# A change to a kernel

A Trainium2 kernel in raw Bass. Each change is traced through the code before it is run; then its result is given, and at the end why.

## The inputs

From the reference program:

~~~python
kernel_name = 'mk_seq_preln_d1_jaxref_r8_426b5c'
~~~

The reference program's inputs, by name, type and shape:

~~~text
L0_attn_x: float32 [4, 1024, 128]
L0_attn_Wq: float32 [128, 768]
L0_attn_Wk: float32 [128, 768]
L0_attn_Wv: float32 [128, 192]
L0_attn_Wb: float32 [128, 6]
L0_attn_Wa: float32 [128, 6]
L0_attn_A_log: float32 [6]
L0_attn_dt_bias: float32 [6]
L0_attn_conv_q: float32 [768, 4]
L0_attn_conv_k: float32 [768, 4]
L0_attn_conv_v: float32 [192, 4]
L0_attn_Wg: float32 [128, 192]
L0_attn_norm_w: float32 [32]
L0_attn_Wo: float32 [192, 128]
L0_ffn_Wqkv: float32 [6, 128, 3072]
L0_ffn_q_scale: float32 [6, 64]
L0_ffn_k_scale: float32 [6, 64]
L0_ffn_Wo: float32 [6, 1024, 128]
L0_ffn_ln_g: float32 [6, 128]
L0_ffn_ln_b: float32 [6, 128]
L0_ffn_W1: float32 [6, 128, 682]
L0_ffn_b1: float32 [6, 682]
L0_ffn_W2: float32 [6, 341, 128]
L0_ffn_b2: float32 [6, 128]
~~~

## The kernel

This version passes the check below. Parts that the changes do not touch are left out, as marked.

~~~python
from contextlib import ExitStack
import numpy as np
import concourse.bass as bass
from concourse import mybir
ALU = mybir.AluOpType
ACT = mybir.ActivationFunctionType
AX = mybir.AxisListType
F32 = mybir.dt.float32
BF16 = mybir.dt.bfloat16
P = 128
NB = 4
L = 1024
NT = L // P
C = NB * P
EPS = 1e-5
H1, DV, KS = 6, 32, 4
VD = H1 * DV
NQK = 2 * H1
NCH = NQK + 2
GW = VD + 2 * H1
LEVELS = 7
ATANH_TERMS = 9
PRE = 4
DEPTH, HEADS, DH, WIN = 6, 16, 64, 32
INNER = HEADS * DH
NP2 = HEADS // 2
FF = 341
FC = 3
FROWS = [P, P, FF - 2 * P]
KX = WIN + P
NW = P // WIN
QK_SCALE = 8.0
MASKED = -1e30
LN_EXP = "natural_log_exp_and_others"
LN_SHIFT = 20
W_Q, W_K, W_V = 0, INNER, 2 * INNER
W_S = 3 * INNER
W_1 = W_S + 4 * DH
W_O = W_1 + 2 * FF
W_2 = W_O + NP2 * P
W_VEC = W_2 + FC * P
V_G, V_B, V_A, V_GATE, V_B2 = 0, 1, 2, 5, 8
WCOLS = W_VEC + 9
HU, UP = HEADS // 2, NP2 // 2
UNITS = 2 * NT
DV1 = DH + 2
ROTS = 6
NIT = UNITS * UP
FIRST, LAST = -4, NIT + 8
VDMA = 16 * NB * 2 * NW
M_ID, M_LE, M_GT, M_MEAN, M_ONES, M_HEADS, M_OFF = 0, 1, 2, 3, 4, 5, 6
NM = M_OFF + 2 * LEVELS
def linker(eng, sem):
    count = [0]
    def link(ins):
        count[0] += 1
        ins.then_inc(sem, 1)
        eng.wait_ge(sem, count[0])
    return link
def over_batches(ap, n=NB):
    return ap.unsqueeze(1).to_broadcast([ap.shape[0], n, ap.shape[1]])
def along(ap, m):
    return ap.unsqueeze(2).to_broadcast([ap.shape[0], ap.shape[1], m])
def blocks(ap, n=NB):
    return ap.rearrange("p (b n) -> p b n", b=n)
def build(nc, x, w1, conv, wo1, rows1, masks, key_mask, rot, weights, out, x1_dram):
    with ExitStack() as whole:
        def names(*words):
            return [whole.enter_context(nc.semaphore(w)) for w in words]
        def sbuf(ctx, name, shape, dt=F32):
            return ctx.enter_context(nc.sbuf_tensor(name, shape, dt))
        banks = whole.enter_context(nc.psum_tensor("banks", [P, 8, 512], F32))
# ... lines 73 to 79 left out
        def c(i):
            return cst[:, i:i + 1]
# ... lines 82 to 93 left out
        def sb(name, shape, dt=F32):
            return sbuf(ctx, name, shape, dt)
# ... lines 96 to 159 left out
            def _(sp):
                for dst, src in ((w[:], w1), (cw[:], conv), (wo[:], wo1), (msk[:], masks),
                                 (rows[:], rows1.partition_broadcast(P))):
                    sp.dma_start(dst, src).then_inc(load_done, 16)
                sp.wait_ge(load_done, 5 * 16)
# ... lines 165 to 179 left out
            def _(a):
                a.wait_ge(load_done, 5 * 16)
                a.wait_ge(init_done, 1)
                a.activation(neg_a[:], rows[:, 0:H1], ACT.Exp).then_inc(init_done, 1)
                a.wait_ge(init_done, 3)
# ... lines 185 to 188 left out
                def _(sp):
                    sp.dma_start(xin[:], x[:, bass.ds(t * P, P), :].rearrange("b p d -> p b d"))\
                        .then_inc(x_loaded, 16)
                    sp.wait_ge(x_loaded, 16)
                    sp.wait_ge(x1_ready, 1)
                    sp.dma_start(x1_dram[:, :, bass.ds(t * P, P)], blocks(x1[:])).then_inc(x1_stored, 16)
                    sp.wait_ge(x1_stored, 16)
# ... lines 196 to 224 left out
                    def norms(chunks):
                        for n in chunks:
                            pe.wait_ge(sq_ready, n + 1)
                            if n >= 2:
                                pe.wait_ge(ln_done, n - 1)
                            pe.matmul(p[n % 2], ones, sq[:, n % 2, :], start=True, stop=True)\
                                .then_inc(ss_ready, 1)
                    def decay(h):
                        pe.wait_ge(gm_ready, h + 1)
                        if h:
                            pe.wait_ge(pm_ready, h)
                        for b in range(NB):
                            s = slice(b * P, (b + 1) * P)
                            pe.matmul(p[6][:, s], gm[:, h % 2, b, :], le, start=True, stop=True)
                            last = pe.matmul(p[7][:, s], le, gm[:, h % 2, b, :], start=True, stop=True)
                        last.then_inc(decay_ready, 1)
                    def products(h):
                        pe.wait_ge(decay_exp, h + 1)
                        for b in range(NB):
                            s = slice(b * P, (b + 1) * P)
                            k_b, q_b = act_qkv[:, H1 + h, s], act_qkv[:, h, s]
                            pe.matmul(p[6][:, s], k_b, k_b, start=True, stop=True)
                            last = pe.matmul(p[7][:, s], k_b, q_b, start=True, stop=True)
                        last.then_inc(kk_ready, 1)
                    def turn_a(h):
                        pe.wait_ge(a_ready, h + 1)
                        pe.wait_ge(pm_ready, h - h % 2 + 2)
                        for b in range(NB):
                            last = pe.transpose(p[6 + h % 2][:, b * P:(b + 1) * P], am[:, h % 2, b, :], ident)
                        last.then_inc(a_turned, 1)
                    def turn_k(h):
                        pe.wait_ge(at_ready, h + 1)
                        for b in range(NB):
                            last = pe.transpose(p[6 + h % 2][:, b * P:(b + 1) * P],
                                                act_qkv[:, H1 + h, b * P:(b + 1) * P], ident)
                        last.then_inc(ktok_ready, 1)
# ... lines 261 to 358 left out
                    def rstd(n, bank_of_var):
                        a.wait_ge(xc_ready, n)
                        a.activation(sq[:, 0, :], xc[:], ACT.Square).then_inc(lnsq_ready, 1)
                        a.wait_ge(var_ready, n)
                        link(a.activation(lg[:, 0, :], bank_of_var, ACT.Ln, bias=c(C_EPS)))
                        a.activation(rs[:, 0, :], lg[:, 0, :], ACT.Exp, scale=-0.5).then_inc(rstd_ready, 1)
                        a.wait_ge(rstd_ready, n)
# ... lines 366 to 369 left out
                    def take(n):
                        m = P if n < NCH - 1 else VD - P
                        a.wait_ge(proj_ready, n + 1)
                        if n >= PRE:
                            a.wait_ge(conv_ready, n - PRE + 1)
                            a.wait_ge(tail_kept, n - PRE + 1)
                        a.activation(pre[0:m, n % PRE, :, KS - 1:], blocks(p[n % 4][0:m, :]), ACT.Copy)\
                            .then_inc(pre_ready, 1)
                    def last_tap(n):
                        m = P if n < NCH - 1 else VD - P
                        if n >= PRE:
                            a.wait_ge(silu_ready, n - PRE + 1)
                        a.activation(cv[0:m, n % PRE, :], p[n % 4][0:m, :], ACT.Copy,
                                     scale=cw[0:m, n, KS - 1:KS]).then_inc(tap_ready, 1)
                    def silu(n):
                        a.wait_ge(conv_ready, n + 1)
                        a.activation(act_qkv[:, n, :], cv[:, n % PRE, :], ACT.Silu).then_inc(silu_ready, 1)
# ... lines 387 to 403 left out
                    def decays(h):
                        a.wait_ge(decay_ready, h + 1)
                        if h >= 2:
                            a.wait_ge(pm_ready, h - 1)
                        a.activation(gat[:, h % 2, :, :], blocks(p[6]), ACT.Exp)
                        a.activation(gam[:, h % 2, :, :], blocks(p[7]), ACT.Exp).then_inc(decay_exp, 1)
                    def take_at(h):
                        a.wait_ge(a_turned, h + 1)
                        if h >= 2:
                            a.wait_ge(ao_ready, (h // 2) * 2 * (LEVELS - 1))
                        a.activation(at[:, h % 2, :, :], blocks(p[6 + h % 2]), ACT.Copy).then_inc(at_ready, 1)
                    def take_kt(h):
                        a.wait_ge(ktok_ready, h + 1)
                        a.activation(kt[:, h % 2, :, :], blocks(p[6 + h % 2]), ACT.Copy).then_inc(kt_ready, 1)
# ... lines 418 to 500 left out
                    def done(ins, sem, n):
                        ins.then_inc(sem, 1)
                        v.wait_ge(sem, n)
                    def layer_norm(n, src, bank_of_mean, dst):
                        v.wait_ge(mean_ready, n)
                        ins = v.tensor_tensor(xc[:], src, bank_of_mean, ALU.subtract)
                        ins.then_inc(xc_ready, 1)
                        v.wait_ge(xc_ready, n)
                        v.wait_ge(rstd_ready, n)
                        ins = v.tensor_tensor(dst, blocks(xc[:]), blocks(rs[:, 0, :]), ALU.mult)
                        ins.then_inc(xn_ready, 1)
                        v.wait_ge(xn_ready, n)
                    layer_norm(1, xt[:], p[1], blocks(xn[:]))
                    def tap_count(n, tap):
                        return n // 2 * 2 * (KS - 2) + 2 * tap + n % 2 + 1
# ... lines 516 to 559 left out
                    def masked_decay(h):
                        if h >= 2:
                            v.wait_ge(decay_ready, h - 1)
                        for b in range(NB):
                            ins = v.tensor_scalar(gm[:, h % 2, b, :], gt, t24[:, 0, b, h:h + 1], None, ALU.mult)
                        ins.then_inc(gm_ready, 1)
# ... lines 566 to 588 left out
                    def first_t(h):
                        x = h % 2
                        v.wait_ge(a_ready, h + 1)
                        link(v.tensor_tensor(tmp[:, x, :, :], am[:, x, :, :], over_batches(msk[:, M_OFF, :]),
                                             ALU.mult))
                        if h >= 2:
                            v.wait_ge(p1_ready, h // 2 * 2 * (LEVELS - 1) - 1 + x)
                        link(v.tensor_tensor(tr[:, x, :, :], over_batches(ident), tmp[:, x, :, :], ALU.subtract))
                    def first_tt(h):
                        x = h % 2
                        v.wait_ge(at_ready, h + 1)
                        link(v.tensor_tensor(tmp[:, x, :, :], at[:, x, :, :],
                                             over_batches(msk[:, M_OFF + LEVELS, :]), ALU.mult))
                        v.tensor_tensor(tt[:, x, :, :], over_batches(ident), tmp[:, x, :, :], ALU.subtract)\
                            .then_inc(t_ready, 1)
# ... lines 604 to 663 left out
                    done(v.tensor_reduce(om[:, 0, :], osq[:].rearrange(flat, h=H1), AX.X, ALU.add), om_ready, 1)
                    link(v.tensor_tensor(sg[:].rearrange(flat, h=H1), sg[:].rearrange(flat, h=H1),
                                         over_batches(rows[:, 2 * H1:2 * H1 + DV], NB * H1), ALU.mult))
                    v.wait_ge(ostd_ready, 1)
                    link(v.tensor_tensor(o[:].rearrange(flat, h=H1), o[:].rearrange(flat, h=H1),
                                         along(om[:, 2, :], DV), ALU.mult))
                    done(v.tensor_tensor(o[:], o[:], sg[:], ALU.mult), on_ready, 1)
                    v.wait_ge(wo_ready, 1)
                    done(v.tensor_tensor(x1[:], p[2], xt[:], ALU.add), x1_ready, 1)
                    layer_norm(2, x1[:], p[3], y[:, :, bass.ds(t * P + 1, P)])
            nc.all_engine_barrier(sems_to_clear=range(first, x1_stored.num + 1))
def ffn_products(g):
    if g < 8:
        return ()
    return {2: ("mean",), 3: ("var",), 4: tuple(("gate", i) for i in range(FC)),
            5: tuple(("lin", i) for i in range(FC)), 6: ("down",)}.get(g % 8, ())
def turns(g):
    U = (g + 4) // 4
    if U >= UNITS:
        return (None,) * 4
    return ((None,) * 4, (None, None, None, ("k", U, 0)), (("k", U, 1), ("k", U, 2), None, ("k", U, 3)),
            tuple(("q", U, b) for b in range(NB)))[g % 4]
def local_layers(nc, sbuf, names, p, banks, y, msk, ident, c, cols, key_mask, rot, weights):
    C_EPS, C_ZERO, C_NORM, C_NSC = cols
    mean_m = msk[:, M_MEAN, :]
    out_bank, turn_bank = p[3], p[2]
    sc = banks[:, 4:6, 0:NB * 2 * WIN]
    sc_in = sc.rearrange("p h (b n) -> p h b n", b=NB)
    pv = banks[:, 6:8, 0:NB * DV1].rearrange("p h (b n) -> p h b n", b=NB)
    with ExitStack() as ctx:
        def sb(name, shape, dt=F32):
            return sbuf(ctx, name, shape, dt)
        w = sb("w2s", [P, WCOLS])
        base = sb("base", [P, NT, 4, DH])
        tabs = sb("tabs", [P, NT, 4, DH])
        kmask = sb("kmask", [P, NT, 2 * WIN], BF16)
        idb = sb("idb", [P, P], BF16)
        kx = sb("kx", [P, NP2, NB, KX])
        qt = sb("qt", [P, NP2, C])
        v_tok = sb("v_tok", [P, NB, HU, DV1])
        v2 = sb("v2", [P, 2, NB, NW, UP * DV1])
        xs = sb("xs", [P, 2, C])
        sq = sb("sq2", [P, 2, C])
        prod = sb("prod", [P, 2, 2, HU, DH])
        turn = sb("turn", [P, ROTS, HU, DH])
        ss = sb("ss", [P, 2, NB, HU])
        lns = sb("lns", [P, NB, HU])
        rs = sb("rs2", [P, 2, NB, HU])
        e = sb("e", [P, 2, NB, 2, 2 * WIN])
        pt = sb("pt", [P, 2, C])
        att = sb("att", [P, 2, NB, 2, DH])
        ot = sb("ot2", [P, 3, C])
        mx = sb("mx", [P, 2, NB])
        rc = sb("rc", [P, 2, NB])
        y1 = sb("y1", [P, NB, 1 + P])
        xf = sb("xf", [P, C])
        xc = sb("xc2", [P, C])
        hid = msk[:, M_OFF:M_OFF + FC * NB, :].rearrange("p (i b) n -> p i (b n)", b=NB)
        w_init, w_loaded, next_loaded, init_ready = names("w_init", "w_loaded", "next_loaded", "init_ready")
        (tab_ready, xs_ready, a_done, a_free0, a_free1, sq_done, red_done, ln_done, stat_done,
         add_done, rot_done, t_done, t_taken, kept, vd0, vd1, v_moved, scores_ready, max_done,
         sub_done, exp_done, pv_done, rc_done, att_done, o_done, res_done, xf_ready, sq1_ready,
         lnv_done, rstd_ready, xn_ready, carry_done, xm_done) = names(
            "tab2_ready", "xs2_ready", "a_done", "a_free0", "a_free1", "sq2_done", "red_done", "ln2_done",
            "stat_done", "add_done", "rot_done", "t_done", "t_taken", "kept", "vd0", "vd1", "v_moved",
            "scores_ready", "max_done", "sub_done", "exp_done", "pv_done", "rc_done", "att_done",
            "o2_done", "res_done", "xf_ready", "sq1_ready", "lnv_done", "rstd2_ready", "xn2_ready",
            "carry_done", "xm_done")
        a_free, vd = (a_free0, a_free1), (vd0, vd1)
        def vec(i, n=P):
            return w[0:n, W_VEC + i:W_VEC + i + 1]
        a_use, t_use = {}, {}
        for g in range(FIRST, LAST):
            for n in range(2):
                if g + 4 < NIT:
                    a_use["x", g, n] = len(a_use)
            for name in ffn_products(g):
                a_use["c", g // 8 - 1, name] = len(a_use)
            if g + 4 < NIT:
                a_use["x", g, 2] = len(a_use)
            order = turns(g)
            if 0 <= g - 1 < NIT:
                t_use["att", g - 1] = len(t_use)
            if order[0]:
                t_use[order[0]] = len(t_use)
            if 0 <= g < NIT:
                t_use["p", g] = len(t_use)
            for r in order[1:]:
                if r:
                    t_use[r] = len(t_use)
        def item_use(U, i):
            return a_use["x", 4 * U - 4 + i // 3, i % 3]
        def a_bank(n):
            return p[n % 2]
        with nc.Block() as block:
            @block.sync
            def _(sp):
                sp.dma_start(sq[:, 0, :], key_mask).then_inc(w_init, 16)
                sp.dma_start(base[:], rot).then_inc(w_loaded, 16)
                sp.dma_start(w[:, 0:W_1], weights[0, :, 0:W_1]).then_inc(w_loaded, 16)
                sp.wait_ge(w_loaded, 32)
            @block.vector
            def _(v):
                for ap in (y[:, :, 0:1], kx[:], v2[:], y1[:], qt[:]):
                    v.memset(ap, 0.0)
                v.memset(v_tok[:], 1.0)
                v.tensor_copy(idb[:], ident).then_inc(init_ready, 1)
                v.wait_ge(w_init, 16)
                v.tensor_copy(kmask[:].rearrange("p t n -> p (t n)"), sq[:, 0, :]).then_inc(init_ready, 1)
                v.wait_ge(init_ready, 2)
        nc.all_engine_barrier(sems_to_clear=range(w_init.num, init_ready.num + 1))
        def layer_program(layer):
            with nc.Block(no_gpsimd_drain=True) as block:
                @block.sync
                def _(sp):
                    sp.dma_start(w[:, W_1:], weights[bass.ds(layer, 1), :, W_1:].rearrange("l p n -> p (l n)"))\
                        .then_inc(w_loaded, 16)
                    for U in range(UNITS):
                        h, t = U % 2, U // 2
                        if t:
                            sp.wait_ge(pv_done, 4 * (U - 1))
                            for x in range(2):
                                sp.dma_start(v2[x * 64:x * 64 + WIN, h, :, 0, :],
                                             v2[x * 64 + WIN:(x + 1) * 64, h, :, NW - 1, :]).then_inc(v_moved, 16)
                            sp.wait_ge(v_moved, 32 * (U - 1))
                        for b in range(NB):
                            n = item_use(U, 8 + b)
                            sp.wait_ge(a_free[n % 2], n // 2 + 1)
                            for x in range(2):
                                src = v_tok[:, b, x * UP:(x + 1) * UP, :].rearrange("p h d -> p (h d)")
                                sp.dma_start(v2[x * 64 + WIN:(x + 1) * 64, h, b, 0, :], src[0:WIN, :])\
                                    .then_inc(vd[h], 16)
                                for i in range(1, NW):
                                    sp.dma_start(v2[x * 64:(x + 1) * 64, h, b, i, :],
                                                 src[(i - 1) * WIN:(i + 1) * WIN, :]).then_inc(vd[h], 16)
                    sp.wait_ge(vd0, VDMA * NT)
                    sp.wait_ge(vd1, VDMA * NT)
                    sp.wait_ge(tab_ready, 1)
                    sp.wait_ge(a_done, item_use(UNITS - 1, 11) + 1)
                    sp.dma_start(w[:, 0:W_1], weights[bass.ds(layer + 1, 1), :, 0:W_1]
                                 .rearrange("l p n -> p (l n)")).then_inc(next_loaded, 16)
                    sp.wait_ge(next_loaded, 16)
                    sp.wait_ge(w_loaded, 16)
                @block.tensor
                def _(pe):
                    def bank_free(n):
                        if n >= 2:
                            pe.wait_ge(a_free[n % 2], n // 2)
                    def turn_free(n):
                        if n:
                            pe.wait_ge(t_taken, n)
                    def project(g, n):
                        i = (g % 4) * 3 + n
                        U = (g + 4) // 4
                        t, h, kind, b = U // 2, U % 2, i // 4, i % 4
                        use = a_use["x", g, n]
                        if i == 0:
                            pe.wait_ge(xs_ready, 2 * t + 2)
                        bank_free(use)
                        at = (W_K, W_Q, W_V)[kind] + h * 512
                        pe.matmul(a_bank(use), xs[:, t % 2, b * P:(b + 1) * P], w[:, at:at + 512],
                                  start=True, stop=True).then_inc(a_done, 1)
                    def scores(g):
                        U, j, t = g // 4, (g // 4 % 2) * 4 + g % 4, g // 8
                        pe.wait_ge(t_taken, t_use["q", U, 3] + 1)
                        if g:
                            pe.wait_ge(sub_done, g)
                        for h in range(2):
                            pe.matmul(blocks(sc[:, h, :]), idb[:],
                                      kmask[:, t:t + 1, :].to_broadcast([P, NB, 2 * WIN]),
                                      start=True, stop=False, skip_group_check=True)
                        for b in range(NB):
                            for n in range(NW):
                                for h in range(2):
                                    r = slice(h * DH, (h + 1) * DH)
                                    last = pe.matmul(
                                        sc[n * WIN:(n + 1) * WIN, h, b * 2 * WIN:(b + 1) * 2 * WIN],
                                        qt[r, j, b * P + n * WIN:b * P + (n + 1) * WIN],
                                        kx[r, j, b, n * WIN:(n + 2) * WIN],
                                        start=False, stop=True, skip_group_check=True)
                        last.then_inc(scores_ready, 1)
                    def turn_heads(r):
                        kind, U, b = r
                        seq = U * 8 + (4 if kind == "q" else 0) + b
                        pe.wait_ge(rot_done, seq + 1)
                        turn_free(t_use[r])
                        src = turn[:, seq % ROTS, :, :].rearrange("p h d -> p (h d)")
                        for i in range(UP):
                            last = pe.transpose(turn_bank[:, i * P:(i + 1) * P], src[:, i * P:(i + 1) * P], ident)
                        last.then_inc(t_done, 1)
                    def turn_probs(g):
                        pe.wait_ge(exp_done, g + 1)
                        turn_free(t_use["p", g])
                        for b in range(NB):
                            last = pe.transpose(turn_bank[:, b * P:(b + 1) * P],
                                                e[:, g % 2, b, :, :].rearrange("p h n -> p (h n)"), ident)
                        last.then_inc(t_done, 1)
                    def values(g):
                        U, i = g // 4, g % 4
                        h2, t = U % 2, U // 2
                        pe.wait_ge(t_taken, t_use["p", g] + 1)
                        if i == 0:
                            pe.wait_ge(vd[h2], VDMA * (t + 1))
                            if t:
                                pe.wait_ge(v_moved, 32 * (U - 1))
                        if g:
                            pe.wait_ge(att_done, g)
                        for b in range(NB):
                            for n in range(NW):
                                for h in range(2):
                                    r = slice(h * DH, (h + 1) * DH)
                                    last = pe.matmul(
                                        pv[n * WIN:(n + 1) * WIN, h, b, :],
                                        pt[r, g % 2, b * P + n * WIN:b * P + (n + 1) * WIN],
                                        v2[r, h2, b, n, i * DV1:(i + 1) * DV1],
                                        start=True, stop=True, skip_group_check=True)
                        last.then_inc(pv_done, 1)
                    def turn_att(g):
                        pe.wait_ge(att_done, g + 1)
                        turn_free(t_use["att", g])
                        for b in range(NB):
                            last = pe.transpose(turn_bank[:, b * P:(b + 1) * P],
                                                att[:, g % 2, b, :, :].rearrange("p h n -> p (h n)"), ident)
                        last.then_inc(t_done, 1)
                    def output(g):
                        j = g % NP2
                        pe.wait_ge(t_taken, t_use["att", g] + 1)
                        if g == 0:
                            pe.wait_ge(w_loaded, 16)
                        if j == 0 and g:
                            pe.wait_ge(res_done, g // 8)
                        pe.matmul(out_bank, w[:, W_O + j * P:W_O + (j + 1) * P], ot[:, g % 3, :],
                                  start=(j == 0), stop=(j == NP2 - 1)).then_inc(o_done, 1)
                    def ffn(t, name):
                        n = a_use["c", t, name]
                        bank_free(n)
                        if name == "mean":
                            pe.wait_ge(xf_ready, 2 * t + 2)
                            pe.matmul(a_bank(n), mean_m, xf[:], start=True, stop=True).then_inc(a_done, 1)
                        elif name == "var":
                            pe.wait_ge(sq1_ready, t + 1)
                            pe.matmul(a_bank(n), mean_m, hid[:, 0, :], start=True, stop=True).then_inc(a_done, 1)
                        elif name == "down":
                            for i in range(FC):
                                m = a_use["c", t, ("lin", i)]
                                pe.wait_ge(a_free[m % 2], m // 2 + 1)
                                r = FROWS[i]
                                last = pe.matmul(a_bank(n), w[0:r, W_2 + i * P:W_2 + (i + 1) * P], hid[0:r, i, :],
                                                 start=(i == 0), stop=(i == FC - 1))
                            last.then_inc(a_done, 1)
                        else:
                            which, i = name
                            pe.wait_ge(xn_ready, t + 1)
                            r = FROWS[i]
                            at = W_1 + i * P + (FF if which == "gate" else 0)
                            pe.matmul(a_bank(n)[0:r, :], w[:, at:at + r], xf[:], start=True, stop=True)\
                                .then_inc(a_done, 1)
                    for g in range(FIRST, LAST):
                        feed, attend, behind = g + 4 < NIT, 0 <= g < NIT, 0 <= g - 1 < NIT
                        order = turns(g)
                        if feed:
                            project(g, 0)
                        if attend:
                            scores(g)
                        if behind:
                            turn_att(g - 1)
                        if feed:
                            project(g, 1)
                        if order[0]:
                            turn_heads(order[0])
                        for name in ffn_products(g):
                            ffn(g // 8 - 1, name)
                        if attend:
                            turn_probs(g)
                        if feed:
                            project(g, 2)
                        if order[1]:
                            turn_heads(order[1])
                        if behind:
                            output(g - 1)
                        if order[2]:
                            turn_heads(order[2])
                        if attend:
                            values(g)
                        if order[3]:
                            turn_heads(order[3])
                @block.scalar
                def _(a):
                    def square(g, n):
                        i = (g % 4) * 3 + n
                        U = (g + 4) // 4
                        use = a_use["x", g, n]
                        a.wait_ge(a_done, use + 1)
                        if i < 8:
                            r = U * 8 + i
                            if r >= 2:
                                a.wait_ge(red_done, r - 1)
                            a.activation(sq[:, r % 2, :], a_bank(use), ACT.Square).then_inc(sq_done, 1)
                        else:
                            if U:
                                a.wait_ge(vd[(U - 1) % 2], VDMA * ((U - 1) // 2 + 1))
                            a.activation(v_tok[:, i - 8, :, 0:DH],
                                         a_bank(use).rearrange("p (h d) -> p h d", h=HU), ACT.Copy)\
                                .then_inc(a_free[use % 2], 1)
                    def inverse_norms(q):
                        a.wait_ge(red_done, 4 * q + 4)
                        a.activation(lns[:], ss[:, q % 2, :, :], ACT.Ln, scale=2.0 ** LN_SHIFT,
                                     bias=c(C_NORM)).then_inc(ln_done, 1)
                        a.wait_ge(ln_done, q + 1)
                        if q >= 2:
                            a.wait_ge(rot_done, 4 * q - 4)
                        a.activation(rs[:, q % 2, :, :], lns[:], ACT.Exp, scale=-0.5, bias=c(C_NSC))\
                            .then_inc(stat_done, 1)
                    def take_heads(r):
                        kind, U, b = r
                        h = U % 2
                        a.wait_ge(t_done, t_use[r] + 1)
                        if U >= 2:
                            a.wait_ge(scores_ready, 4 * (U - 1))
                        src = turn_bank.rearrange("p (i n) -> p i n", i=UP)
                        if kind == "k":
                            if U >= 2:
                                a.wait_ge(kept, U - 1)
                            a.activation(kx[:, h * UP:(h + 1) * UP, b, WIN:KX], src, ACT.Copy).then_inc(t_taken, 1)
                        else:
                            a.activation(qt[:, h * UP:(h + 1) * UP, b * P:(b + 1) * P], src, ACT.Copy)\
                                .then_inc(t_taken, 1)
                    def take_probs(g):
                        a.wait_ge(t_done, t_use["p", g] + 1)
                        if g >= 2:
                            a.wait_ge(pv_done, g - 1)
                        a.activation(pt[:, g % 2, :], turn_bank, ACT.Copy).then_inc(t_taken, 1)
                    def take_att(g):
                        a.wait_ge(t_done, t_use["att", g] + 1)
                        if g >= 3:
                            a.wait_ge(o_done, g - 2)
                        a.activation(ot[:, g % 3, :], turn_bank, ACT.Copy).then_inc(t_taken, 1)
                    def exponents(g):
                        a.wait_ge(sub_done, g + 1)
                        a.activation(e[:, g % 2, :, :, :], e[:, g % 2, :, :, :], ACT.Exp, scale=QK_SCALE)\
                            .then_inc(exp_done, 1)
                    def ffn(t, k):
                        if k == 2:
                            n = a_use["c", t, "mean"]
                            a.wait_ge(a_free[n % 2], n // 2 + 1)
                            if t:
                                n = a_use["c", t - 1, "down"]
                                a.wait_ge(a_done, n + 1)
                            a.activation(hid[:, 0, :], xc[:], ACT.Square).then_inc(sq1_ready, 1)
                        elif k == 3:
                            n = a_use["c", t, "var"]
                            a.wait_ge(a_done, n + 1)
                            a.activation(hid[:, 1, :], a_bank(n), ACT.Ln, bias=c(C_EPS))\
                                .then_inc(a_free[n % 2], 1)
                            a.wait_ge(a_free[n % 2], n // 2 + 1)
                            a.activation(hid[:, 2, :], hid[:, 1, :], ACT.Exp, scale=-0.5).then_inc(rstd_ready, 1)
                        elif k == 4:
                            if t == 0:
                                a.wait_ge(w_loaded, 16)
                            a.wait_ge(xn_ready, t + 1)
                            for i in range(FC):
                                n = a_use["c", t, ("gate", i)]
                                a.wait_ge(a_done, n + 1)
                                a.activation(hid[0:FROWS[i], i, :], a_bank(n)[0:FROWS[i], :], ACT.Gelu,
                                             bias=vec(V_GATE + i, FROWS[i])).then_inc(a_free[n % 2], 1)
                            a.preload_act_table_set(LN_EXP)
                    a.preload_act_table_set(LN_EXP)
                    for g in range(FIRST, LAST):
                        feed, attend, behind = g + 4 < NIT, 0 <= g < NIT, 0 <= g - 1 < NIT
                        order, group = turns(g), 2 * ((g + 4) // 4)
                        if feed:
                            square(g, 0)
                        if behind:
                            take_att(g - 1)
                        if feed:
                            square(g, 1)
                        if attend:
                            exponents(g)
                        if order[0]:
                            take_heads(order[0])
                        if feed and g % 4 == 1:
                            inverse_norms(group)
                        if 8 <= g:
                            ffn(g // 8 - 1, g % 8)
                        if attend:
                            take_probs(g)
                        if feed:
                            square(g, 2)
                        if order[1]:
                            take_heads(order[1])
                        if order[2]:
                            take_heads(order[2])
                        if feed and g % 4 == 2:
                            inverse_norms(group + 1)
                        if order[3]:
                            take_heads(order[3])
                @block.gpsimd
                def _(gp):
                    def swapped_sum(U, i):
                        r = U * 8 + i
                        use = item_use(U, i)
                        gp.wait_ge(a_free[use % 2], use // 2 + 1)
                        if r >= ROTS:
                            m = r - ROTS
                            gp.wait_ge(t_done, t_use["kq"[m // 4 % 2], m // 8, m % 4] + 1)
                        halves = "p h (s d) -> p h s d"
                        gp.tensor_tensor(turn[:, r % ROTS, :, :].rearrange(halves, s=2),
                                         prod[:, r % 2, 0, :, :].rearrange(halves, s=2),
                                         prod[:, r % 2, 1, :, :].rearrange(halves, s=2)[:, :, ::-1, :],
                                         ALU.add).then_inc(add_done, 1)
                    def normalise(U, i):
                        r, q, b = U * 8 + i, U * 2 + i // 4, i % 4
                        gp.wait_ge(stat_done, q + 1)
                        gp.wait_ge(add_done, r + 1)
                        gp.tensor_tensor(turn[:, r % ROTS, :, :], turn[:, r % ROTS, :, :],
                                         along(rs[:, q % 2, b, :], DH), ALU.mult).then_inc(rot_done, 1)
                    for U in range(UNITS):
                        for i in range(0, 4):
                            swapped_sum(U, i)
                        for i in range(0, 4):
                            normalise(U, i)
                        for i in range(4, 8):
                            swapped_sum(U, i)
                        for i in range(4, 8):
                            normalise(U, i)
                @block.vector
                def _(v):
                    def rotate(g, n):
                        i = (g % 4) * 3 + n
                        U = (g + 4) // 4
                        use = a_use["x", g, n]
                        if i >= 8:
                            return
                        r, t, kind = U * 8 + i, U // 2, i // 4
                        v.wait_ge(sq_done, r + 1)
                        if r >= 2:
                            v.wait_ge(add_done, r - 1)
                        which = slice(2, 4) if kind == 0 else slice(0, 2)
                        v.tensor_tensor(prod[:, r % 2, :, :, :],
                                        a_bank(use).rearrange("p (h d) -> p h d", h=HU).unsqueeze(1)
                                        .to_broadcast([P, 2, HU, DH]),
                                        tabs[:, t, which, :].unsqueeze(2).to_broadcast([P, 2, HU, DH]),
                                        ALU.mult).then_inc(a_free[use % 2], 1)
                    def sums(g, n):
                        i = (g % 4) * 3 + n
                        U = (g + 4) // 4
                        if i >= 8:
                            return
                        r, q, b = U * 8 + i, U * 2 + i // 4, i % 4
                        if q >= 2:
                            v.wait_ge(stat_done, q - 1)
                        v.tensor_reduce(ss[:, q % 2, b, :], sq[:, r % 2, :].rearrange("p (h d) -> p h d", h=HU),
                                        AX.X, ALU.add).then_inc(red_done, 1)
                    def keep_keys(U):
                        h = U % 2
                        v.wait_ge(scores_ready, 4 * (U - 1))
                        v.tensor_copy(kx[:, h * UP:(h + 1) * UP, :, 0:WIN],
                                      kx[:, h * UP:(h + 1) * UP, :, P:KX]).then_inc(kept, 1)
                    def shifted_in(t):
                        half, at = P // 2, t * P
                        if t >= 2:
                            v.wait_ge(a_done, item_use(2 * t - 3, 11) + 1)
                        v.tensor_copy(blocks(xs[0:half, t % 2, :]), y[0:half, :, at + 1:at + 1 + P])\
                            .then_inc(xs_ready, 1)
                        v.tensor_copy(blocks(xs[half:P, t % 2, :]), y[half:P, :, at:at + P]).then_inc(xs_ready, 1)
                    def shifted_scores(g):
                        v.wait_ge(scores_ready, g + 1)
                        v.tensor_reduce(mx[:], sc_in, AX.X, ALU.max).then_inc(max_done, 1)
                        v.wait_ge(max_done, g + 1)
                        if g >= 2:
                            v.wait_ge(t_done, t_use["p", g - 2] + 1)
                        v.tensor_tensor(e[:, g % 2, :, :, :].rearrange("p b h n -> p h b n"), sc_in,
                                        mx[:].unsqueeze(3).to_broadcast([P, 2, NB, 2 * WIN]), ALU.subtract)\
                            .then_inc(sub_done, 1)
                    def normalise(g):
                        v.wait_ge(pv_done, g + 1)
                        v.reciprocal(rc[:].unsqueeze(3), pv[:, :, :, DH:DH + 1]).then_inc(rc_done, 1)
                        v.wait_ge(rc_done, g + 1)
                        if g >= 2:
                            v.wait_ge(t_done, t_use["att", g - 2] + 1)
                        v.tensor_tensor(att[:, g % 2, :, :, :].rearrange("p b h n -> p h b n"), pv[:, :, :, 0:DH],
                                        rc[:].unsqueeze(3).to_broadcast([P, 2, NB, DH]), ALU.mult)\
                            .then_inc(att_done, 1)
                    def ffn(t, k):
                        if k == 1:
                            v.wait_ge(o_done, 8 * t + 8)
                            if t:
                                v.tensor_copy(y1[:, :, 0:1], y1[:, :, P:P + 1]).then_inc(carry_done, 1)
                            else:
                                v.memset(y1[:, :, 0:1], 0.0).then_inc(carry_done, 1)
                            v.wait_ge(carry_done, t + 1)
                            v.tensor_tensor(y1[:, :, 1:1 + P], blocks(out_bank), y[:, :, t * P + 1:t * P + 1 + P],
                                            ALU.add).then_inc(res_done, 1)
                            v.wait_ge(res_done, t + 1)
                            half = P // 2
                            v.tensor_copy(blocks(xf[0:half, :]), y1[0:half, :, 1:1 + P]).then_inc(xf_ready, 1)
                            v.tensor_copy(blocks(xf[half:P, :]), y1[half:P, :, 0:P]).then_inc(xf_ready, 1)
                        elif k == 2:
                            n = a_use["c", t, "mean"]
                            v.wait_ge(a_done, n + 1)
                            v.wait_ge(xf_ready, 2 * t + 2)
                            v.tensor_tensor(xc[:], xf[:], a_bank(n), ALU.subtract).then_inc(a_free[n % 2], 1)
                        elif k == 3:
                            v.wait_ge(rstd_ready, t + 1)
                            v.tensor_tensor(xc[:], xc[:], hid[:, 2, :], ALU.mult).then_inc(xm_done, 1)
                            v.wait_ge(xm_done, t + 1)
                            if t == 0:
                                v.wait_ge(w_loaded, 16)
                            v.tensor_scalar(xf[:], xc[:], vec(V_G), vec(V_B), ALU.mult, ALU.add)\
                                .then_inc(xn_ready, 1)
                        elif k == 5:
                            for i in range(FC):
                                n, r = a_use["c", t, ("lin", i)], FROWS[i]
                                m = a_use["c", t, ("gate", i)]
                                v.wait_ge(a_done, n + 1)
                                v.wait_ge(a_free[m % 2], m // 2 + 1)
                                v.scalar_tensor_tensor(hid[0:r, i, :], a_bank(n)[0:r, :], vec(V_A + i, r),
                                                       hid[0:r, i, :], ALU.add, ALU.mult)\
                                    .then_inc(a_free[n % 2], 1)
                        elif k == 6:
                            n = a_use["c", t, "down"]
                            v.wait_ge(a_done, n + 1)
                            v.scalar_tensor_tensor(y[:, :, t * P + 1:t * P + 1 + P], blocks(a_bank(n)), vec(V_B2),
                                                   y1[:, :, 1:1 + P], ALU.add, ALU.add).then_inc(a_free[n % 2], 1)
                    v.tensor_tensor(tabs[:].rearrange("p t i d -> p t (i d)"),
                                    base[:].rearrange("p t i d -> p t (i d)"),
                                    over_batches(w[:, W_S:W_S + 4 * DH], NT), ALU.mult).then_inc(tab_ready, 1)
                    shifted_in(0)
                    v.wait_ge(tab_ready, 1)
                    for g in range(FIRST, LAST):
                        feed, attend = g + 4 < NIT, 0 <= g < NIT
                        U = (g + 4) // 4
                        if feed:
                            rotate(g, 0)
                        if attend:
                            shifted_scores(g)
                        if feed:
                            if g % 4 == 0 and U >= 2:
                                keep_keys(U)
                            sums(g, 0)
                            rotate(g, 1)
                        if 8 <= g:
                            ffn(g // 8 - 1, g % 8)
                        if feed:
                            sums(g, 1)
                            rotate(g, 2)
                        if attend:
                            normalise(g)
                        if feed:
                            sums(g, 2)
                        if g % 8 == 3 and g < NIT - 8:
                            shifted_in(g // 8 + 1)
            nc.all_engine_barrier(sems_to_clear=range(w_loaded.num, xm_done.num + 1))
        with nc.Fori(0, DEPTH) as layer:
            layer_program(layer)
def final_sum(nc, sbuf, names, p, y, ident, x1_dram, out):
    with ExitStack() as ctx:
        x1 = sbuf(ctx, "x1f", [P, NB, P])
        s = sbuf(ctx, "sf", [P, NB, P])
        o = sbuf(ctx, "of", [P, NB, P])
        x1_loaded, sum_ready, sum_turned, out_ready, out_stored = names(
            "x1_loaded", "sum_ready", "sum_turned", "out_ready", "out_stored")
        with nc.Fori(0, NT) as t:
            with nc.Block(no_gpsimd_drain=True) as block:
                @block.sync
                def _(sp):
                    sp.dma_start(x1[:], x1_dram[:, :, bass.ds(t * P, P)]).then_inc(x1_loaded, 16)
                    sp.wait_ge(out_ready, 1)
                    sp.dma_start(out[:, bass.ds(t * P, P), :].rearrange("b p d -> p b d"), o[:])\
                        .then_inc(out_stored, 16)
                    sp.wait_ge(out_stored, 16)
                @block.vector
                def _(v):
                    v.wait_ge(x1_loaded, 16)
                    v.tensor_tensor(s[:], x1[:], y[:, :, bass.ds(t * P + 1, P)], ALU.add).then_inc(sum_ready, 1)
                    v.wait_ge(sum_ready, 1)
                @block.tensor
                def _(pe):
                    pe.wait_ge(sum_ready, 1)
                    for b in range(NB):
                        last = pe.transpose(p[0][:, b * P:(b + 1) * P], s[:, b, :], ident)
                    last.then_inc(sum_turned, 1)
                    pe.wait_ge(sum_turned, 1)
                @block.scalar
                def _(a):
                    a.wait_ge(sum_turned, 1)
                    a.activation(o[:], blocks(p[0]), ACT.Copy).then_inc(out_ready, 1)
                    a.wait_ge(out_ready, 1)
            nc.all_engine_barrier(sems_to_clear=range(x1_loaded.num, out_stored.num + 1))
def shape_constants():
    i, j = np.arange(P)[:, None], np.arange(P)[None, :]
    m = np.zeros((P, NM, P), np.float32)
    m[:, M_ID], m[:, M_LE], m[:, M_GT] = i == j, i <= j, i > j
    m[:, M_MEAN], m[:, M_ONES], m[:, M_HEADS] = 1.0 / P, 1.0, i // DH == j // DH
    for n in range(LEVELS):
        s = 1 << n
        low = (i // (2 * s) == j // (2 * s)) & (i // s % 2 == 1) & (j // s % 2 == 0)
        m[:, M_OFF + n], m[:, M_OFF + LEVELS + n] = low, low.T
    key = np.zeros((P, NT, 2 * WIN), np.float32)
    r, k = (np.arange(P) % WIN)[:, None], np.arange(2 * WIN)[None, :]
    hidden = np.where(k < WIN, k < r, k - WIN > r)
    key[:] = np.where(hidden, MASKED, 0.0)[:, None, :]
    key[0:WIN, 0, 0:WIN] = MASKED
    half = np.arange(0, DH, 2, dtype=np.float32)
    inv_freq = (1.0 / 10000.0 ** (half / np.float32(DH))).astype(np.float32)
    pos = np.arange(L, dtype=np.float32)
    f = (pos[:, None] * inv_freq[None, :]).astype(np.float32).astype(np.float64)
    base = ((half + np.float32(0.4 * DH)) / np.float32(1.4 * DH)).astype(np.float64)
    scale = base[None, :] ** ((pos - L // 2) / (WIN // 2))[:, None].astype(np.float64)
    full = np.tile(scale, (1, 2))
    cos, sin = np.tile(np.cos(f), (1, 2)), np.tile(np.sin(f), (1, 2))
    sin[:, DH // 2:] *= -1.0
    tab = np.stack([cos * full, sin * full, cos / full, sin / full], axis=1)
    tab = tab.reshape(NT, P, 4, DH).transpose(1, 0, 2, 3).astype(np.float32)
    return m, key.reshape(P, NT * 2 * WIN), np.ascontiguousarray(tab)
def laid_out(d):
    g = {k: np.asarray(v) for k, v in d.items()}
    a = {k[8:]: v for k, v in g.items() if k.startswith("L0_attn_")}
    f = {k[7:]: v for k, v in g.items() if k.startswith("L0_ffn_")}
    def rows(m, n):
        full = np.zeros((n * P, m.shape[1]), np.float32)
        full[:m.shape[0]] = m
        return full.reshape(n, P, -1).transpose(1, 0, 2).reshape(P, -1)
    w1 = np.concatenate([a["Wq"], a["Wk"], a["Wv"], a["Wg"], a["Wb"], a["Wa"]], axis=1)
    conv = rows(np.concatenate([a["conv_q"], a["conv_k"], a["conv_v"]]), NCH).reshape(P, NCH, KS)
    wo1 = rows(a["Wo"], 2).reshape(P, 2, P)
    rows1 = np.concatenate([a["A_log"], a["dt_bias"], a["norm_w"]])
    v_cols = (np.arange(INNER).reshape(2, UP, 2, DH).transpose(0, 2, 1, 3)).reshape(-1)
    per_layer = []
    for i in range(DEPTH):
# ... lines 1294 to 1300 left out
        per_layer.append(np.concatenate([wq, wk, wv[:, v_cols], np.tile(scales, (P, 1)), f["W1"][i],
# ... lines 1302 to 1306 left out
def program(nc, arrays):
    ap = {n: nc.dram_tensor(f"in_{n}", v.shape, mybir.dt.from_np(v.dtype), kind="ExternalInput").ap()
          for n, v in arrays.items()}
    out = nc.dram_tensor("out", (NB, L, P), F32, kind="ExternalOutput").ap()
    x1_dram = nc.dram_tensor("x1_dram", (P, NB, L), F32, kind="Internal").ap()
    build(nc, ap["x"], ap["w1"], ap["conv"], ap["wo1"], ap["rows1"], ap["masks"],
          ap["key_mask"], ap["rot"], ap["weights"], out, x1_dram)
def kernel(**inputs):
    import concourse.bacc as bacc
    from concourse.bass_utils import run_bass_kernel_spmd as run
    nc = bacc.Bacc("TRN2", target_bir_lowering=False, num_devices=1)
    arrays = {n: np.ascontiguousarray(v) for n, v in laid_out(inputs).items()}
    program(nc, arrays)
    r = run(nc, [{f"in_{n}": v for n, v in arrays.items()}], core_ids=[0])
    return r.results[0]["out"]
~~~

## The check

Each version is built for the chip and then run in the instruction-level simulator with its race detector on. The run must end, and the outputs must be finite and agree with the reference within bounds. A version can fail by a data race, a semaphore race, a deadlock, NaN or inf, wrong values, a read of memory that it has not written, or a refusal by the build. The simulator fills memory that was never written with NaN and refuses most reads of bytes that still belong to an earlier tile.

## Change 1, to the kernel above

~~~diff
--- before.py
+++ after.py
@@ -742,10 +742,10 @@
             if g + 4 < NIT:
                 a_use["x", g, 2] = len(a_use)
             order = turns(g)
+            if order[0]:
+                t_use[order[0]] = len(t_use)
             if 0 <= g - 1 < NIT:
                 t_use["att", g - 1] = len(t_use)
-            if order[0]:
-                t_use[order[0]] = len(t_use)
             if 0 <= g < NIT:
                 t_use["p", g] = len(t_use)
             for r in order[1:]:
@@ -926,13 +926,15 @@
                         if attend:
                             scores(g)
                         if behind:
-                            turn_att(g - 1)
+                            values(g - 1)
                         if feed:
                             project(g, 1)
                         if order[0]:
                             turn_heads(order[0])
                         for name in ffn_products(g):
                             ffn(g // 8 - 1, name)
+                        if behind:
+                            turn_att(g - 1)
                         if attend:
                             turn_probs(g)
                         if feed:
@@ -943,8 +945,6 @@
                             output(g - 1)
                         if order[2]:
                             turn_heads(order[2])
-                        if attend:
-                            values(g)
                         if order[3]:
                             turn_heads(order[3])
                 @block.scalar
@@ -1033,8 +1033,6 @@
                         order, group = turns(g), 2 * ((g + 4) // 4)
                         if feed:
                             square(g, 0)
-                        if behind:
-                            take_att(g - 1)
                         if feed:
                             square(g, 1)
                         if attend:
@@ -1045,6 +1043,8 @@
                             inverse_norms(group)
                         if 8 <= g:
                             ffn(g // 8 - 1, g % 8)
+                        if behind:
+                            take_att(g - 1)
                         if attend:
                             take_probs(g)
                         if feed:
@@ -1201,15 +1201,15 @@
                             if g % 4 == 0 and U >= 2:
                                 keep_keys(U)
                             sums(g, 0)
+                        if 0 <= g - 1 < NIT:
+                            normalise(g - 1)
+                        if feed:
                             rotate(g, 1)
                         if 8 <= g:
                             ffn(g // 8 - 1, g % 8)
                         if feed:
                             sums(g, 1)
                             rotate(g, 2)
-                        if attend:
-                            normalise(g)
-                        if feed:
                             sums(g, 2)
                         if g % 8 == 3 and g < NIT - 8:
                             shifted_in(g // 8 + 1)
~~~

### Trace

1. Hunks in order.
   - `t_use`: within a step, `order[0]` is now numbered before `("att", g-1)`. This numbers turn bank `p[2]`, `t_done` and `t_taken`.
   - PE: `values(g - 1)` replaces `turn_att(g - 1)` after `scores(g)`. `turn_att(g - 1)` moves to just before `turn_probs(g)`, and the old `values(g)` is removed. Touched: `pv` (banks 6, 7), `pt`, `v2`, `att`, `pv_done`.
   - ACT: `take_att(g - 1)` moves after `ffn` and before `take_probs(g)` (`ot`).
   - DVE: `normalise(g - 1)` runs between `sums(g, 0)` and `rotate(g, 1)`, and the old `normalise(g)` is removed (`rc`, `att`, `att_done`).

2. Do the three turn-bank orders agree?
   - Numbering: order[0], att g-1, p g, order[1..3]. PE: `turn_heads(order[0])`, ffn, `turn_att`, `turn_probs`, then the rest. ACT: `take_heads(order[0])`, ffn, `take_att`, `take_probs`, then the rest.
   - At g=2, order[0]=("k",1,1), then att 1, p 2, ("k",1,2), ("k",1,3), the same on both engines. At g=0, `behind` is false everywhere.
   - Each transpose waits `t_taken >= n` and each take waits `t_done >= n+1`, so the bank alternates strictly.

3. Which steps issue what at the ends?
   - values(0) runs at g=1 and values(NIT-1) at g=NIT, with NIT=64 and LAST=72. DVE's guard `0 <= g - 1 < NIT` gives normalise 0 at g=1 and 63 at g=64.
   - All 64 occur once on each engine, and every helper derives its counts from its argument.

4. `pt` now lives longer. Can `take_probs(g)` overwrite data that values(g-1) needs?
   - It writes `pt[:, g % 2]` after `pv_done >= g-1`, so values(g-2) has finished. At g=10 it writes slot 0 after values(8), while values(9) reads slot 1. values(9) itself waits `t_taken >= t_use["p", 9] + 1`. The slots hold.

5. `pv`, `rc`, `att`, `ot`.
   - values(n) waits `att_done >= n`, so DVE has finished reading banks 6 and 7. normalise(n) waits `pv_done >= n+1` before reading.
   - The `rc` write at n follows the `att` multiply of n-1 through att_done, values(n) and pv_done. `att[n%2]` is rewritten after `t_done >= t_use["att", n-2] + 1`, a count that uses the new numbering. `ot[:, n%3]` waits `o_done >= n-2`.

6. `v2` is read a step later. Can SP overwrite it early?
   - For U=2 (t=1) SP waits `pv_done >= 4`, meaning values 0..3 of unit 0 have finished, and only then moves rows in half 0. values(8), now at g=9, waits `vd[0] >= VDMA*2` and `v_moved >= 32`.
   - Unit 4 cannot add to vd0 before pv_done 12, which follows values(8). The `vd0` count is therefore a full count with no later increment mixed in.
   - Could SP's later release stall ACT? Copying unit U to `v_tok` begins at g=4U-2 and needs SP's unit U-1, which needs values(4U-9), issued at step 4U-8. No cycle.

7. Is there a circular wait in a plain step?
   - values(g-1) needs take_probs(g-1) and normalise(g-2), both of step g-1. normalise(g-1) follows rotate(g,0), shifted_scores(g) and sums(g,0). Those need project(g,0), scores(g) and square(g,0), all ahead of values or of anything that waits for it. `keep_keys` at g=4U-4 needs scores through g-1.
   - take_att(g-1) blocks ACT until normalise(g-1) and turn_att. ACT has already issued square(g,1) and exponents(g), and DVE needs square(g,2) only for rotate(g,2), after normalise. Closed.

8. FFN steps, since ffn now precedes `turn_att` on PE and `take_att` on ACT.
   - g%8=2: PE mean waits `xf_ready`, from the previous step. DVE's subtract follows normalise(g-1), whose values(g-1) is already issued. ACT then squares.
   - g%8=3: var needs sq1_ready from step 2. ACT Ln/Exp releases DVE's `rstd_ready`.
   - g%8=4: gate 1 needs the bank of project(g,1), freed by rotate(g,1) or by the ACT copy. gate 2 needs ACT's Gelu of gate 0, which is ahead of take_att.
   - g%8=5: lin banks are freed by rotate(g,1) and DVE's ffn, neither of which needs turn_att(g-1). `down` at 6 uses frees from step 5.
   - g=8t+9: DVE waits `o_done >= 8t+8`. output(8t+7) is in PE step 8t+8. output(8t+8) waits `res_done` in PE step 8t+9, after values(8t+8) lets DVE reach that residual add. No cycle.

9. Pool: `swapped_sum` waits on `t_done` for the turn of r-6. For r=8U+7 that is ("k",U,1), order[0] at g=4U-2, issued before turn_att. Its slot `turn[r % 6]` is guarded by the renumbered count. `take_heads` waits `scores_ready >= 4(U-1)`, from earlier steps.

10. Engine neighbours: sums(g,1), rotate(g,2), sums(g,2) keep their order. `sq` reuse waits `red_done >= r-1`, and sums(g,0) comes before normalise. `take_att` is a Copy after the Gelu group and the table preload, and the Trainium skill's ScalarE page puts copy in every table set. No operand, shape or space changes.

11. Weighing: no fault is found. The riskiest access is the later values(g-1) read of `pt` and `v2`, closed by `a.wait_ge(pv_done, g - 1)` and `sp.wait_ge(pv_done, 4 * (U - 1))`. The left-out lines belong to the shared setup, the first phase and the layout, which the diff does not touch. The forecast is a pass.

Verdict before the run: it passes the check (chance of passing: 94 in 100).

### Result

The version passed the check. It also gave the right result on a Trainium2 chip.

## Why change 1 passed

A near version deadlocked:

~~~text
DeadlockException: Deadlock detected!
simulate(): machine quiescent with 5 timeline(s) still parked — deadlock:
  Core 0: ACT waits for PE, PE waits for ACT.
  The program has branches, so an instruction said to be still to come may never run.
  Core 0: ACT is stuck at I-10184 (EventSemaphore, just before kernel.py:1000): t_done (Sem182) is 55 and must be >= 56. PE I-3004 (Matmult, kernel.py:852) adds 1 on each pass of its loop, and PE is stuck in that loop at I-4336; 255 more instructions would add to it.
[cut]
~~~

From that version to this one:

~~~diff
--- before.py
+++ after.py
@@ -1042,8 +1042,8 @@
                         if feed and g % 4 == 1:
                             inverse_norms(group)
+                        if 8 <= g:
+                            ffn(g // 8 - 1, g % 8)
                         if behind:
                             take_att(g - 1)
-                        if 8 <= g:
-                            ffn(g // 8 - 1, g % 8)
                         if attend:
                             take_probs(g)
~~~

The fragile place is step g=12, where the gate products share banks 0 and 1 with the projections. Bank use alternates, so gate 2 takes the bank of gate 0. `bank_free` holds PE until `a_free` is raised by ACT's Gelu of gate 0. On PE, `ffn` now precedes `turn_att(g - 1)`. ACT must therefore run `ffn(g // 8 - 1, g % 8)` before `take_att(g - 1)`, and this version does.

The near version puts `take_att(g - 1)` first. Counting `t_use` gives 8 entries through g=-1 and 55 through g=11. Step 12 has no `order[0]`, so ("att", 11) is index 55 and `take_att(11)` waits for `t_done` 56. The message shows 55 against 56. PE has not reached `turn_att(11)`, and it likely stands at gate 2, waiting for the Gelu that ACT has queued behind `take_att`. The printed part of the message says that PE waits for ACT and is stuck at I-4336, and names no semaphore that PE waits on.

The rule comes from the code: each engine program must issue an instruction that frees a bank before it waits on work which the other engine issues only after taking that bank. Renumbering `t_use` alone does not ensure this.

The trace in hindsight. The forecast was right. Step 8 decided it: gate 2 needs the Gelu of gate 0, "which is ahead of take_att". The near run confirms that this order is necessary.

One clause of step 8 is false: at g%8=4 the bank of `project(g,1)` is "freed by rotate(g,1) or by the ACT copy". There i = 0*3+1 = 1, below 8, so only `rotate` frees it. Step 8 is also incomplete on two later reuses: at g%8=5 lin 0 takes the bank of `project(g,0)`, and at g%8=6 `down` does too, so both also wait for `rotate(g,0)` of the same step. DVE issues that first in the step, so the conclusion stands.

Step 2 shows matching turn orders, but by itself would not have exposed the near version's deadlock, whose turn order is the same. The pass settles the circular-wait doubts of steps 6, 7 and 8 for this program. No step rested on left-out lines.

To carry over. When a transpose and its evacuation move past a group of products that recycles two PSUM banks, check every bank reuse inside the group: the engine that frees the bank must reach that instruction before waiting for the moved transpose.
